# A change to a kernel

A Trainium2 kernel in raw Bass. Each change is traced through the code before it is run; then its result is given, and at the end why.

## The inputs

From the reference program:

~~~python
kernel_name = 'mk_vit_tower_d2_tok_img1024_r4_6803d2'
~~~

The reference program's inputs, by name, type and shape:

~~~text
x: float32 [16, 3, 96, 96]
L0_tok_W: float32 [768, 256]
L0_attn_fwd_Wz: float32 [4, 256, 256]
L0_attn_fwd_bz: float32 [4, 256]
L0_attn_fwd_Wh: float32 [4, 256, 256]
L0_attn_fwd_bh: float32 [4, 256]
L0_attn_bwd_Wz: float32 [4, 256, 256]
L0_attn_bwd_bz: float32 [4, 256]
L0_attn_bwd_Wh: float32 [4, 256, 256]
L0_attn_bwd_bh: float32 [4, 256]
L0_attn_fusion_W: float32 [256, 512]
L0_attn_fusion_b: float32 [256]
L0_attn_ln_gamma: float32 [256]
L0_attn_ln_beta: float32 [256]
L0_ffn_gate_w: float32 [8, 256]
L0_ffn_gate_up_proj: float32 [8, 2048, 256]
L0_ffn_down_proj: float32 [8, 256, 1024]
L1_attn_wq: float32 [8, 256, 64]
L1_attn_wk: float32 [8, 256, 64]
L1_attn_wv: float32 [8, 256, 64]
L1_attn_wo: float32 [8, 64, 256]
L1_attn_w_lr: float32 [256, 2]
L1_attn_w_target: float32 [256, 256]
L1_attn_w_gates: float32 [256, 8]
L1_attn_rms_w: float32 [256]
L1_ffn_ln1_g: float32 [256]
L1_ffn_ln1_b: float32 [256]
L1_ffn_w1: float32 [1024, 256]
L1_ffn_b1: float32 [1024]
L1_ffn_ln2_g: float32 [1024]
L1_ffn_ln2_b: float32 [1024]
L1_ffn_w2: float32 [256, 1024]
L1_ffn_b2: float32 [256]
~~~

## The kernel

This version passes the check below. Parts that the changes do not touch are left out, as marked.

~~~python
from contextlib import ExitStack
import concourse.bass as bass
from concourse import mybir
F32 = mybir.dt.float32
F32R = mybir.dt.float32r
ALU = mybir.AluOpType
ACT = mybir.ActivationFunctionType
AX_X = mybir.AxisListType.X
P = 128
B, S = 16, 36
T = B * S
H = 256
KH = H // P
NT = T // 2
TT = 96
JT = NT // TT
FLAT = 768
KF = FLAT // P
L = 4
UNITS = 4
STEPS = L * UNITS
E = 8
I = 1024
KI = I // P
HEADS, DH = 8, 64
AT = 2 * S
NAT = T // AT
EPS = 1e-5
RMS_EPS = 1.1920928955078125e-07
MASKED = -1e30
C = 192
CT = C // TT
PASSES = T // C
RUNS = (E, E * (PASSES - 1))
ROW = H + 1 + E
SPARE = C
NX = 3
V_BZ, V_BH, V_GAM, V_BET, V_FB, V_RMS = 0, 16, 32, 34, 36, 38
V_L1G, V_L1B, V_B1, V_GB2, V_B2, V_N = 40, 42, 44, 52, 68, 70
LN_IN = 0
LN_GRU = 2
LN_MOE = 18
LN_ATT = 20
LN_MLP = 22
LN_OUT = 24
LN_ALL = 24
def tower(nc, patches, w_tok, w_gru, w_fus, vecs, w_gate, w_up, w_down, w_qkv, w_gates, w_o, w_1, w_2, slots, mixed, out):
    with ExitStack() as ctx:
        def sb(name, shape, dt=F32):
            return ctx.enter_context(nc.sbuf_tensor(name, shape, dt))
        def sem(name):
            return ctx.enter_context(nc.semaphore(name))
        bank = ctx.enter_context(nc.psum_tensor("bank", [P, 8, 512], F32))
# ... lines 54 to 57 left out
        vec = sb("vec", [P, V_N])
        wr = sb("wr", [P, KH, E])
        wqkv = xp[:].rearrange("p k t -> p (k t)")[:, 0:KH * 3 * HEADS * DH].rearrange("p (k n) -> p k n", k=KH)
        wga = sb("wga", [P, KH, HEADS])
        wo = wt[:, 0:4, :]
# ... lines 63 to 66 left out
        ones = sb("ones", [P, P])
# ... lines 68 to 79 left out
        xn = sb("xn", [P, KH, T])
# ... lines 81 to 98 left out
        s_load = {n: sem("s_load_" + n) for n in
                  ("wg0", "wg1", "wg2", "wg3", "wf", "vec", "wr", "wqkv", "wga", "wo", "w1", "w2")}
# ... lines 101 to 115 left out
        s_norm = sem("s_norm")
        s_aff = sem("s_aff")
# ... lines 118 to 124 left out
        s_v = sem("s_v")
        chain = [0]
        def link(dve, ins):
            chain[0] += 1
            ins.then_inc(s_v, 1)
            dve.wait_ge(s_v, chain[0])
        def bias_column(s):
            l, _, d, _ = unit(s)
            return (l * 2 + d) * 2
        def both(x):
            return x[:].rearrange("p k t -> p (k t)")
        def unit(s):
            return s // UNITS, s % UNITS, s % 2, (s % UNITS) // 2
        def spread_bank(i):
            return 5 + i % 2
        def spreads(i):
            return i + 1 if i < LN_MOE else i - 1
        def mean_bank(i):
            if i == LN_MOE - 1:
                return 3
            if LN_GRU <= i < LN_MOE:
                return 7
            return 6 + i % 2
        def stat_bank(i):
            if LN_GRU <= i < LN_MOE or i % 2 == 0 or i >= LN_OUT:
                return 4
            return 6
        def half(n):
            return slice(n * NT, (n + 1) * NT)
        def ln_source(i):
            if LN_GRU <= i < LN_MOE:
                return yy[(i - LN_GRU) % UNITS]
            return h[:, :, half(i % 2)]
        def ln_target(i):
            if LN_GRU <= i < LN_MOE:
                return yy[(i - LN_GRU) % UNITS]
            return xn[:, :, half(i % 2)]
        def affine_count(i):
            return max(0, min(i + 1, LN_MOE - UNITS) - LN_GRU) + max(0, i + 1 - LN_ATT)
        wgf = wg[:].rearrange("p l d g k n -> p (l d g k n)")
# ... lines 165 to 171 left out
        before = sb("before", [TT, TT]); not_before = sb("not_before", [TT, TT], mybir.dt.bfloat16)
# ... lines 173 to 191 left out
        NAMES = ("turn", "xg", "gu", "sig", "act", "dmm", "yt", "yp", "yw")
# ... lines 193 to 200 left out
        qt, kt = [x[:].rearrange("p u k t -> p (u k t)").rearrange("p (m t) -> p m t", t=T) for x in (gru_x, gru_y)]
        vt = wdn2[0:AT].rearrange("p i k n -> p (i k n)").rearrange("p (t n) -> p t n", t=NAT)
        ot = wgf[:, 4 * T:8 * T].rearrange("p (m t) -> p m t", t=T)
        gex = sb("gex", [AT, NAT, HEADS])
        sc, pt = [[x[0:AT].rearrange("p k t -> p (k t)").rearrange("p (e t) -> p e t", t=AT) for x in b]
                  for b in (zz + tt[:1], aa)]
        NSC = len(sc)
        rmax = [sb(f"rmax{i}", [AT, HEADS]) for i in range(2)]; rsum = sb("rsum", [AT, HEADS]); rden = sb("rden", [AT, HEADS])
        s_qk = sem("s_qk"); s_qkc = sem("s_qkc"); s_vg = sem("s_vg"); s_vgc = sem("s_vgc"); s_ge = sem("s_ge")
        s_sc = sem("s_sc"); s_scf = sem("s_scf"); s_ex = sem("s_ex"); s_pn = sem("s_pn")
        s_ptp = sem("s_ptp"); s_pt = sem("s_pt"); s_o = sem("s_o"); s_oc = sem("s_oc")
        s_wo = sem("s_wo"); s_ha = sem("s_ha")
        q1 = arena[:, 0:2048].rearrange("p (k n) -> p k n", k=KH)
        q2 = arena[:, 2048:4096].rearrange("p (k n) -> p k n", k=KI)
        w1 = wup[1][:, 0, :].rearrange("p (k n) -> p k n", k=KH)
        w2 = wup[1][:, 1, :].rearrange("p (k n) -> p k n", k=KI)
        qtmp = wup[0]
        asum = sb("asum", [P, 2]); ws = sb("ws", [P, 2]); wsi = sb("wsi", [P, 2])
        OUTWARD = {2: (0,), 3: (1,), 5: (2,), 6: (3,), 8: (4,), 9: (5,), 10: (6,), 12: (7,)}
# ... lines 220 to 223 left out
        vh = sb("vh", [P, KI, 2], F32R); vl = sb("vl", [P, KI, 2], F32R)
        gb = sb("gb", [P, KH, 2]); gbn = sb("gbn", [P, KH])
        s_gb = sem("s_gb"); s_mg = sem("s_mg")
# ... lines 227 to 229 left out
        s_abs = sem("s_abs"); s_absp = sem("s_absp"); s_q2 = sem("s_q2")
# ... lines 231 to 234 left out
        def _(sp):
            for k in range(KF):
                sp.dma_start(wt[:, k, :], w_tok[k * P:(k + 1) * P, :]).then_inc(s_in[k], 16)
                sp.dma_start(xp[:, k, :], patches[k * P:(k + 1) * P, :]).then_inc(s_in[k], 16)
            sp.dma_start(vec[:], vecs).then_inc(s_load["vec"], 16)
            for l in range(L):
                sp.dma_start(wg[:, l], w_gru[l].rearrange("d g (k p) n -> p d g k n", p=P)).then_inc(s_load[f"wg{l}"], 16)
                if l == 0:
                    sp.dma_start(wf[:], w_fus.rearrange("(k p) n -> p k n", p=P)).then_inc(s_load["wf"], 16)
            sp.dma_start(wr[:], w_gate.rearrange("(k p) n -> p k n", p=P)).then_inc(s_load["wr"], 16)
            sp.wait_ge(s_empty, 3)
            for u in range(CT):
# ... lines 247 to 250 left out
            def up_load(c, x):
                if x >= 2:
                    sp.wait_ge(ps[c]["gu"], (x - 1) * KI)
                sp.dma_start(wup[x % 2][:], w_up[x % E].rearrange("(k p) n -> p k n", p=P)).then_inc(s_upw[c][x % 2], 16)
            def down_load(c, x):
                if x >= 2:
                    sp.wait_ge(ps[c]["dmm"], x - 1)
                sp.dma_start(wdn[x % 2], w_down[x % E].rearrange("(k p) n -> p k n", p=P)).then_inc(s_dnw[c][x % 2], 16)
            def rows_load(c, x):
                if x >= NX:
                    sp.wait_ge(ps[c]["yw"], x - NX + 1)
                for u in range(CT):
                    at = x % E * T + (c + x // E) * C + u * TT
                    sp.dma_start(xs[x % NX][:, u, :], slots[at:at + TT, :]).then_inc(s_rows[c][x % NX], 16)
# ... lines 265 to 326 left out
            def power(i):
                pool.wait_ge(s_ve, i + 1)
                if 2 <= i < LN_MOE or i >= LN_MLP:
                    pool.wait_ge(s_bc, spreads(i - 2))
                n = i - LN_MOE
                root = rmoe[:, n * JT:(n + 1) * JT] if 0 <= n < 2 else rm[i % 2][:, 0:3]
                pool.tensor_tensor(root, ve[i % 2][:], half_neg[0:TT, :], ALU.pow).then_inc(s_pow, 1)
            for i in range(2):
                power(LN_IN + i)
            def edge(s):
                at = 0 if s % 2 == 0 else S - 1
                pool.wait_ge(s_clip, s + 1)
                pool.memset(ac[:, at::S], 0.0).then_inc(s_edge, 1)
# ... lines 340 to 401 left out
        def _(pe):
            def stay_warm(count, b=7, rows=P):
                for _ in range(count):
                    pe.matmul(bank[0:rows, b, 0:NT], zero16[:, 0:rows], zero16[:], start=True, stop=True)
            def ln_mean(i, src):
                for k in range(KH):
                    last = pe.matmul(bank[:, mean_bank(i), 0:NT], avg[:], src[:, k, :], start=(k == 0), stop=(k == KH - 1))
                last.then_inc(s_mean, 1)
            def ln_square(i):
                added = LN_GRU <= i < LN_MOE - 2
                if added:
                    pe.wait_ge(s_pre, i - LN_GRU + 1)
                else:
                    pe.wait_ge(s_sq, i + 1)
                if i >= 1:
                    pe.wait_ge(s_ve, i)
                for j in range(JT):
                    for k in range(1 if added else KH):
                        last = pe.matmul(bank[0:TT, stat_bank(i), j:j + 1], sq[i % 2][:, k, j * TT:(j + 1) * TT], mean_h[:],
                                         start=(k == 0), stop=(added or k == KH - 1))
                last.then_inc(s_st, 1)
            def out_sums(i):
                pe.wait_ge(s_stc, i - LN_OUT)
                for c, src in enumerate((ysum[i % 2], sq[i % 2][:, 0, :])):
                    for j in range(JT):
                        last = pe.matmul(bank[0:TT, 4, c * JT + j:c * JT + j + 1], src[:, j * TT:(j + 1) * TT], mean_i[:],
                                         start=True, stop=True)
                last.then_inc(s_st, 1)
            def ln_spread(i):
                pe.wait_ge((s_pow if i < LN_OUT else s_rm), i + 1 if i < LN_OUT else i - LN_OUT + 1)
                if i >= 2 and not LN_ATT <= i < LN_MLP:
                    pe.wait_ge(s_norm, spreads(i - 1 if i > LN_OUT else i - 2))
                for c in range(1 if i < LN_OUT else 2):
                    b = spread_bank(i) if i < LN_OUT else 5 + c
                    for j in range(JT):
                        last = pe.transpose(bank[:, b, j * TT:(j + 1) * TT],
                                            rm[i % 2][:, c * JT + j:c * JT + j + 1].broadcast_to([TT, P]), ident[0:TT, 0:TT])
                last.then_inc(s_bc, 1)
            def shift_bias(m):
                pe.wait_ge(s_load["wf"], 16)
                pe.wait_ge(s_load["vec"], 16)
                for k in range(4):
                    last = pe.matmul(bank[:, 3, m:m + 1], wf[:, k, m * P:(m + 1) * P], vec[:, V_BET + k % 2:V_BET + k % 2 + 1],
                                     start=(k == 0), stop=(k == 3))
                last.then_inc(s_wb, 1)
            def ln_pair(i, ready, step=1):
                for n in range(2):
                    pe.wait_ge(ready, (n + 1) * step)
                    ln_mean(i + n, h[:, :, half(n)])
                stay_warm(8, 4)
                ln_square(i)
                if i == LN_IN:
                    shift_bias(0)
                else:
                    stay_warm(4, 5)
                pe.wait_ge(s_cen, i + 2)
                ln_square(i + 1)
                if i == LN_IN:
                    shift_bias(1)
                else:
                    stay_warm(5, 5)
                ln_spread(i)
                ln_spread(i + 1)
                stay_warm(10, 4)
# ... lines 466 to 545 left out
            def logits(n):
                pe.wait_ge(s_cen, LN_MOE + n + 1)
                for j in range(n * JT, (n + 1) * JT):
                    for k in range(KH):
                        last = pe.matmul(bank[0:TT, 5, j * E:(j + 1) * E], xn[:, k, j * TT:(j + 1) * TT], wr[:, k, :],
                                         start=(k == 0), stop=(k == KH - 1))
                last.then_inc(s_logit, 1)
# ... lines 553 to 661 left out
            ln_pair(LN_ATT, s_add)
            pe.wait_ge(s_load["wqkv"], 16)
            pe.wait_ge(s_load["wga"], 16)
            for q in range(16):
                n, c, m = q // 8, q % 8 // 4, q % 4
                if q % 8 == 0:
                    pe.wait_ge(s_aff, affine_count(LN_ATT + n))
                if q == 2:
                    pe.wait_ge(s_norm, spreads(LN_ATT + 1))
                if q >= 4:
                    pe.wait_ge(s_qkc, q - 3)
                for k in range(KH):
                    last = pe.matmul(bank[:, q % 4, 0:NT], wqkv[:, k, c * 512 + m * P:c * 512 + (m + 1) * P],
                                     xn[:, k, half(n)], start=(k == 0), stop=(k == KH - 1))
                last.then_inc(s_qk, 1)
            pe.wait_ge(s_qkc, 16)
            pe.wait_ge(s_abs, 2)
            pe.matmul(bank[:, 7, 0:2], ones[:], asum[:], start=True, stop=True).then_inc(s_absp, 1)
            for t in range(NAT):
                if t >= 2:
                    pe.wait_ge(s_vgc, t - 1)
                for k in range(KH):
                    pe.matmul(bank[0:AT, 2 * (t % 2), :], xn[:, k, t * AT:(t + 1) * AT], wqkv[:, k, 1024:1536],
                              start=(k == 0), stop=(k == KH - 1))
                for k in range(KH):
                    last = pe.matmul(bank[0:AT, 2 * (t % 2) + 1, 0:HEADS], xn[:, k, t * AT:(t + 1) * AT], wga[:, k, :],
                                     start=(k == 0), stop=(k == KH - 1))
                last.then_inc(s_vg, 1)
            pe.wait_ge(s_vgc, NAT)
            pe.wait_ge(s_ge, NAT)
            def scores(t):
                b = (0, 5)[t % 2]
                if t >= 2:
                    pe.wait_ge(s_scf, t - 1)
                    stay_warm(7, b, AT)
                for o in range(2):
                    pe.matmul(bank[0:AT, b + o, 0:4 * AT], identb[:], cmask4[:], start=True, stop=False,
                              skip_group_check=True)
                for e in range(HEADS):
                    r = slice(64 * (e % 2), 64 * (e % 2) + 64)
                    last = pe.matmul(bank[0:AT, b + e % 2, (e // 2) * AT:(e // 2 + 1) * AT],
                                     qt[r, e // 2, t * AT:(t + 1) * AT], kt[r, e // 2, t * AT:(t + 1) * AT],
                                     start=False, stop=True, skip_group_check=True)
                last.then_inc(s_sc, 1)
            def turn(t):
                pe.wait_ge(s_pn, t + 1)
                if t >= 1:
                    pe.wait_ge(s_pt, t)
                for e in range(HEADS):
                    last = pe.transpose(bank[0:AT, 2 + e // 4, (e % 4) * AT:(e % 4 + 1) * AT],
                                        sc[t % NSC][:, e, :], ident[0:AT, 0:AT])
                last.then_inc(s_ptp, 1)
            def values(t):
                pe.wait_ge(s_pt, t + 1)
                if t >= 2:
                    pe.wait_ge(s_oc, t - 1)
                if t == 1:
                    pe.wait_ge(s_gb, 1)
                for e in range(HEADS):
                    r = slice(64 * (e % 2), 64 * (e % 2) + 64)
                    last = pe.matmul(bank[r, (4, 7)[t % 2], (e // 2) * AT:(e // 2 + 1) * AT],
                                     vt[:, t, e * DH:(e + 1) * DH], pt[t % 2][:, (e % 2) * 4 + e // 2, :],
                                     start=True, stop=True)
                last.then_inc(s_o, 1)
            def project(n):
                pe.wait_ge(s_load["wo"], 16)
                pe.wait_ge(s_oc, (n + 1) * NAT // 2)
                for m in range(KH):
                    for k in range(4):
                        last = pe.matmul(bank[:, 2 * n + m, 0:NT], wo[:, k, m * P:(m + 1) * P],
                                         ot[:, k, half(n)], start=(k == 0), stop=(k == 3))
                last.then_inc(s_wo, 1)
            scores(0)
            scores(1)
            pe.wait_ge(s_q2, 1)
            for m in range(KH):
                for k in range(KI):
                    stay_warm(1, 2)
                    for part in (vh, vl):
                        last = pe.matmul(bank[:, 7, 2 * m:2 * m + 2], q2[:, k, m * P:(m + 1) * P], part[:, k, :],
                                         start=(k == 0 and part is vh), stop=(k == KI - 1 and part is vl))
            last.then_inc(s_gbp, 1)
            stay_warm(10, 2)
            for t in range(NAT):
                if t + 2 < NAT:
                    scores(t + 2)
                else:
                    pe.wait_ge(s_scf, t + 1)
                    stay_warm(7, (0, 5)[t % 2], AT)
                if t >= 1:
                    values(t - 1)
                turn(t)
                if t == NAT - 2:
                    project(0)
            stay_warm(6, 5)
            values(NAT - 1)
            pe.wait_ge(s_ha, 1)
            ln_mean(LN_MLP, h[:, :, half(0)])
            project(1)
            pe.wait_ge(s_oc, NAT)
            ln_square(LN_MLP)
            pe.wait_ge(s_ha, 2)
            ln_mean(LN_MLP + 1, h[:, :, half(1)])
            ln_spread(LN_MLP)
            stay_warm(8, 4)
            pe.wait_ge(s_cen, LN_MLP + 2)
            ln_square(LN_MLP + 1)
            stay_warm(9, 4)
            ln_spread(LN_MLP + 1)
            stay_warm(10, 4)
            def hidden(q):
                n, m = q // KI, q % KI
                if m == 0:
                    pe.wait_ge(s_xs, n + 1)
                if q >= 2:
                    pe.wait_ge(s_gel, q - 1)
                for k in range(KH):
                    for part in (xh[n], xl[n]):
                        last = pe.matmul(bank[:, m % 2, 0:NT], q1[:, k, m * P:(m + 1) * P], part[:, k, :],
                                         start=(k == 0 and part is xh[n]), stop=(k == KH - 1 and part is xl[n]))
                last.then_inc(s_u, 1)
            def outward(q):
# ... lines 784 to 787 left out
                if q == 0:
                    pe.wait_ge(s_norm, spreads(LN_MLP + 1))
                if q == KI:
                    pe.wait_ge(s_norm, spreads(LN_OUT))
                for m in range(KH):
                    last = pe.matmul(bank[:, 2 + m, 0:NT], w2[:, k, m * P:(m + 1) * P], gy[n][:, k, :],
# ... lines 794 to 796 left out
            def close(n):
                pe.wait_ge(s_acc, (n + 1) * (KI - 1))
                pe.wait_ge(s_accy, (n + 1) * (KI - 1))
                out_sums(LN_OUT + n)
# ... lines 801 to 826 left out
        def _(sc_):
            def squares(i):
                sc_.wait_ge(s_cen, i + 1)
                if i >= 2:
                    sc_.wait_ge(s_st, i - 1)
                sc_.activation(sq[i % 2][:], ln_target(i), ACT.Square).then_inc(s_sq, 1)
# ... lines 833 to 888 left out
            def turned(c, x):
                sc_.wait_ge(ps[c]["turn"], x + 1)
                if x >= 2:
                    sc_.wait_ge(ps[c]["gu"], (x - 1) * KI)
                sc_.activation(xg[x % 2], bank[:, 6, 0:KH * C].rearrange("p (k t) -> p k t", t=C), ACT.Copy)\
                   .then_inc(ps[c]["xg"], 1)
            def copy_down(c, x):
                sc_.wait_ge(ps[c]["dmm"], x + 1)
                if x >= 1:
                    sc_.wait_ge(ps[c]["yp"], x)
                sc_.activation(down_out[:], bank[:, 7, 0:KH * C].rearrange("p (k t) -> p k t", t=C), ACT.Copy)\
                   .then_inc(ps[c]["yt"], 1)
            def sigmoids(c, x, chunks):
                for m in chunks:
                    sc_.wait_ge(ps[c]["gu"], x * KI + m + 1)
                    if x * KI + m >= 2:
                        sc_.wait_ge(ps[c]["act"], x * KI + m - 1)
                    sc_.activation(sg[m % 2], bank[:, 2 + m % 4, 0:C], ACT.Sigmoid).then_inc(ps[c]["sig"], 1)
                    if m == 5 and 1 <= x < RUNS[c] - 1:
                        turned(c, x + 1)
# ... lines 909 to 927 left out
            for n in range(2):
                affine(LN_ATT + n, V_RMS, None)
            sc_.wait_ge(s_load["w1"], 16)
            sc_.wait_ge(s_load["w2"], 16)
            sc_.activation(qtmp[:, 0, :], w1.rearrange("p k n -> p (k n)"), ACT.Abs,
                           accum_out=asum[:, 0:1]).then_inc(s_abs, 1)
            sc_.activation(qtmp[:, 1, :], w2.rearrange("p k n -> p (k n)"), ACT.Abs,
                           accum_out=asum[:, 1:2]).then_inc(s_abs, 1)
            for q in range(16):
                n, c, m = q // 8, q % 8 // 4, q % 4
                sc_.wait_ge(s_qk, q + 1)
                sc_.activation((qt, kt)[c][:, m, half(n)], bank[:, q % 4, 0:NT], ACT.Copy,
                               scale=DH ** -0.5 if c == 0 else 1.0).then_inc(s_qkc, 1)
            for t in range(NAT):
                sc_.wait_ge(s_vg, t + 1)
                sc_.activation(gex[:, t, :], bank[0:AT, 2 * (t % 2) + 1, 0:HEADS], ACT.Exp, scale=-1.0).then_inc(s_ge, 1)
                sc_.activation(vt[:, t, :], bank[0:AT, 2 * (t % 2), :], ACT.Copy).then_inc(s_vgc, 1)
            def keep_out(t):
                sc_.wait_ge(s_o, t + 1)
                sc_.activation(ot[:, :, t * AT:(t + 1) * AT],
                               bank[:, (4, 7)[t % 2], 0:4 * AT].rearrange("p (e t) -> p e t", e=4),
                               ACT.Copy).then_inc(s_oc, 1)
            for t in range(NAT + 1):
                if t < NAT:
                    sc_.wait_ge(s_scf, t + 1)
                    sc_.activation(sc[t % NSC][:], sc[t % NSC][:], ACT.Exp).then_inc(s_ex, 1)
                if t >= 1:
                    sc_.wait_ge(s_ptp, t)
                    if t >= 3:
                        sc_.wait_ge(s_o, t - 2)
                    sc_.activation(pt[(t - 1) % 2][:].rearrange("p (b e) t -> p b (e t)", b=2),
                                   bank[0:AT, 2:4, 0:4 * AT], ACT.Copy).then_inc(s_pt, 1)
                if t >= 2:
                    keep_out(t - 2)
            keep_out(NAT - 1)
            squares(LN_MLP)
            squares(LN_MLP + 1)
# ... lines 965 to 967 left out
            def mean_part(n):
                sc_.wait_ge(s_gb, 1)
                sc_.wait_ge(s_bc, spreads(LN_OUT + n))
                for m in range(KH):
                    last = sc_.activation((zz, tt)[n][1][:, m, :], bank[:, 6, 0:NT], ACT.Identity, scale=gb[:, m, 0:1],
                                          bias=gbn[:, m:m + 1])
                last.then_inc(s_mg, 1)
            for n in range(2):
                for m in range(KI):
# ... lines 977 to 980 left out
                    sc_.activation(gy[n][:, m, :], bank[:, m % 2, 0:NT], ACT.Gelu, scale=wsi[:, 0:1],
                                   bias=vec[:, V_B1 + m:V_B1 + m + 1]).then_inc(s_gel, 1)
                    sc_.wait_ge(s_gel, q + 1)
                    sc_.activation(gsq[n][:, m, :], gy[n][:, m, :], ACT.Square).then_inc(s_gsq, 1)
            mean_part(1)
            for t in range(6):
                sc_.wait_ge(s_tr, t + 1)
                sc_.activation(oc[:, t, :], bank[0:TT, t % 2, 0:H], ACT.Copy).then_inc(s_trc, 1)
        @block.vector
        def _(dve):
            dve.memset(ones[:], 1.0).then_inc(s_vconst, 1)
            dve.memset(mean_h[:], 1.0 / H).then_inc(s_vconst, 1)
            dve.memset(mean_i[:], 1.0 / I).then_inc(s_vconst, 1)
            dve.memset(avg[:], 1.0 / H).then_inc(s_vconst, 1)
            dve.memset(asum[:], 0.0).then_inc(s_vconst, 1)
            dve.wait_ge(s_load["vec"], 16)
            dve.tensor_scalar(nbz[:], vec[:, V_BZ:V_BZ + 16], -1.0, None, ALU.mult).then_inc(s_vconst, 1)
            def out_var(i):
                stat_, msq_, var_, ve_ = (x[i % 2] for x in (stat, msq, var, ve))
                dve.wait_ge(s_st, i + 1)
                dve.tensor_copy(stat_[:], bank[0:TT, 4, 0:6]).then_inc(s_stc, 1)
                dve.wait_ge(s_stc, i - LN_OUT + 1)
                link(dve, dve.tensor_tensor(msq_[:], stat_[:, 0:3], stat_[:, 0:3], ALU.mult))
                link(dve, dve.tensor_tensor(var_[:], stat_[:, 3:6], msq_[:], ALU.subtract))
                dve.tensor_scalar(ve_[:], var_[:], 0.0, EPS, ALU.max, ALU.add).then_inc(s_ve, 1)
            def out_root(i):
                x = rm[i % 2]
                dve.wait_ge(s_pow, i + 1)
                dve.tensor_tensor(x[:, 3:6], stat[i % 2][:, 0:3], x[:, 0:3], ALU.mult).then_inc(s_rm, 1)
            def wide(b):
                return bank[:, b:b + 1, 0:NT].broadcast_to([P, KH, NT])
            def ln_center(i):
                dve.wait_ge(s_mean, i + 1)
                dve.tensor_tensor(ln_target(i), ln_source(i), wide(mean_bank(i)), ALU.subtract).then_inc(s_cen, 1)
            def ln_eps(i):
                e2 = {LN_ATT: RMS_EPS, LN_MLP: EPS}.get(i - i % 2)
                gain, shift = (1.0, EPS) if e2 is None else (1.0 + e2, e2 * EPS)
                dve.wait_ge(s_st, i + 1)
                if i >= 2:
                    dve.wait_ge(s_pow, i - 1)
                dve.tensor_scalar(ve[i % 2][:], bank[0:TT, stat_bank(i), 0:3], gain, shift, ALU.mult, ALU.add).then_inc(s_ve, 1)
            def ln_norm(i):
                dve.wait_ge(s_bc, spreads(i))
                dve.tensor_tensor(ln_target(i), ln_target(i), wide(spread_bank(i)), ALU.mult).then_inc(s_norm, 1)
            def ln_pair(i):
                for n in range(2):
                    ln_center(i + n)
                for n in range(2):
                    ln_eps(i + n)
                for n in range(2):
                    ln_norm(i + n)
# ... lines 1032 to 1048 left out
            def candidate(s):
                dve.wait_ge(s_gt, s + 1)
                if s >= 2:
                    dve.wait_ge(s_scan, s - 1)
                dve.scalar_tensor_tensor(out=zz[s % 2][:], in0=aa[s % 2][:], scalar=1.0, in1=tt[s % 2][:], op0=ALU.subtract,
                                         op1=ALU.mult).then_inc(s_nb, 1)
            def recur(s):
                b, y = zz[s % 2], yy[s % UNITS]
                dve.wait_ge(s_nb, s + 1)
                dve.wait_ge(s_edge, s + 1)
                to = y if s < UNITS else b
                rev = slice(None) if s % 2 == 0 else slice(None, None, -1)
                dve.tensor_tensor_scan(both(to)[:, rev], ac[:, rev], both(b)[:, rev], 0.0,
                                       ALU.mult, ALU.subtract).then_inc(s_scan, 1)
            def residual(s):
                if s >= UNITS:
                    dve.wait_ge(s_scan, s + 1)
                    dve.wait_ge(s_aff, s - 3)
                    dve.tensor_tensor(yy[s % UNITS][:], zz[s % 2][:], xx[s % UNITS], ALU.add).then_inc(s_y, 1)
            def clip(s):
                dve.wait_ge(s_gz, s + 1)
                if s >= 1:
                    dve.wait_ge(s_scan, s)
                dve.tensor_scalar(ac, both(aa[s % 2]), 1e-8, 1.0, ALU.max, ALU.min).then_inc(s_clip, 1)
# ... lines 1073 to 1095 left out
            def add_fused(n):
                dve.wait_ge(s_fus, n + 1)
                for m in range(KH):
                    last = dve.scalar_tensor_tensor(out=h[:, m, half(n)], in0=bank[:, 2 * n + m, 0:NT],
                                                    scalar=fbias[:, m:m + 1], in1=h[:, m, half(n)],
                                                    op0=ALU.add, op1=ALU.add)
                last.then_inc(s_hf, 1)
# ... lines 1103 to 1108 left out
            def over(x):
                return x[:].rearrange("p (o j) -> p o j", o=1).broadcast_to([TT, E, 6])
            def by_tile(x):
                return x.rearrange("p e j -> p j e")
# ... lines 1113 to 1145 left out
            with nc.allow_low_precision(reason="row numbers: whole, below 4608"):
                dve.tensor_reduce(place[:], dest[:].rearrange("p c e j -> p c j e"), AX_X, ALU.add).then_inc(s_place, 1)
            link(dve, dve.scalar_tensor_tensor(out=seat0[:], in0=keys[:, 0, :], scalar=1.0, in1=msk[:, 0, :],
                                               op0=ALU.add, op1=ALU.mult))
            dve.wait_ge(s_id, 2)
            for j in range(6):
                dve.tensor_scalar(first[:, j, :], seat_row, seat0[:, j:j + 1], None, ALU.is_equal).then_inc(s_first, 1)
            link(dve, dve.tensor_reduce(rone[:], bank[0:1, 7, 6 * E:7 * E], AX_X, ALU.max))
            dve.tensor_scalar(flag[:], rone[:], float(C) + 0.5, None, ALU.is_gt).then_inc(s_flag, 1)
            def activate(c, x, chunks=range(KI)):
                i = x % 2
                if 0 in chunks and x >= 2:
                    dve.wait_ge(ps[c]["dmm"], x - 1)
                for m in chunks:
                    dve.wait_ge(ps[c]["sig"], x * KI + m + 1)
                    dve.tensor_tensor(gt[m % 2], bank[:, 2 + m % 4, 0:C], sg[m % 2], ALU.mult).then_inc(s_vact[c], 1)
                    dve.wait_ge(s_vact[c], x * KI + m + 1)
                    dve.tensor_tensor(act[i][:, m, :], bank[:, 2 + m % 4, 256:256 + C], gt[m % 2],
                                      ALU.mult).then_inc(ps[c]["act"], 1)
            def weigh(c, x):
                i = x % 2
# ... lines 1167 to 1176 left out
            def experts(c):
                activate(c, 0)
                for x in range(1, RUNS[c]):
                    activate(c, x, range(3))
                    weigh(c, x - 1)
                    activate(c, x, range(3, KI))
                weigh(c, RUNS[c] - 1)
# ... lines 1184 to 1192 left out
                    last = dve.tensor_tensor(h[:, m, half(n)], bank[:, 2 * m + n, 0:NT], h[:, m, half(n)], ALU.add)
                last.then_inc(s_add, 1)
            ln_pair(LN_ATT)
            dve.wait_ge(s_absp, 1)
            link(dve, dve.tensor_scalar(wsi[:], bank[:, 7, 0:2], 1.0 / (H * I), 1e-5, ALU.mult, ALU.max))
            link(dve, dve.reciprocal(ws[:], wsi[:]))
            link(dve, dve.reciprocal(wsi[:], ws[:]))
            for c, (w, q) in enumerate(((w1, q1), (w2, q2))):
                flat = w.rearrange("p k n -> p (k n)")
                dve.tensor_scalar(qtmp[:, 0, :], flat, ws[:, c:c + 1], -0.5, ALU.mult, ALU.is_lt).then_inc(s_v, 1)
                dve.tensor_scalar(qtmp[:, 1, :], flat, ws[:, c:c + 1], 0.5, ALU.mult, ALU.is_gt).then_inc(s_v, 1)
                chain[0] += 2
                dve.wait_ge(s_v, chain[0])
                ins = dve.tensor_tensor(q[:].rearrange("p k n -> p (k n)"), qtmp[:, 1, :], qtmp[:, 0, :], ALU.subtract)
                link(dve, ins)
            gbv = vec[:, V_GB2:V_GB2 + 16].rearrange("p (k c) -> p k c", c=2)
            link(dve, dve.tensor_copy(vh[:], gbv))
            dve.tensor_tensor(vl[:], gbv, vh[:].bitcast(F32), ALU.subtract).then_inc(s_q2, 1)
            def softmax_in(t):
                dve.wait_ge(s_sc, t + 1)
                if t >= NSC:
                    dve.wait_ge(s_ptp, t - NSC + 1)
                x, b = sc[t % NSC], (0, 5)[t % 2]
                s4 = bank[0:AT, b:b + 2, 0:4 * AT].rearrange("p b (e t) -> p b e t", e=4)
                link(dve, dve.tensor_reduce(rmax[t % 2][:].rearrange("p (b e) -> p b e", b=2), s4, AX_X, ALU.max))
                dve.tensor_tensor(x.rearrange("p (b e) t -> p b e t", b=2), s4,
                                  rmax[t % 2][:].rearrange("p (b e o) -> p b e o", b=2, o=1).broadcast_to([AT, 2, 4, AT]),
                                  ALU.subtract).then_inc(s_scf, 1)
            def softmax_out(t):
                x = sc[t % NSC]
                dve.wait_ge(s_ex, t + 1)
                link(dve, dve.tensor_reduce(rsum[:], x[:], AX_X, ALU.add))
                link(dve, dve.scalar_tensor_tensor(out=rden[:], in0=gex[:, t, :], scalar=1.0, in1=rsum[:],
                                                   op0=ALU.add, op1=ALU.mult))
                link(dve, dve.reciprocal(rden[:], rden[:]))
                dve.tensor_tensor(x[:], x[:], rden[:].rearrange("p (e o) -> p e o", o=1).broadcast_to([AT, HEADS, AT]),
                                  ALU.mult).then_inc(s_pn, 1)
            softmax_in(0)
            for t in range(NAT):
                if t + 1 < NAT:
                    softmax_in(t + 1)
                softmax_out(t)
                if t == 0:
                    dve.wait_ge(s_gbp, 1)
                    link(dve, dve.tensor_scalar(gb[:], bank[:, 7, 0:4].rearrange("p (m c) -> p m c", c=2), wsi[:, 1:2],
                                                None, ALU.mult))
                    for m in range(KH):
                        link(dve, dve.tensor_tensor(gb[:, m, 1:2], gb[:, m, 1:2], vec[:, V_B2 + m:V_B2 + m + 1], ALU.add))
                    dve.tensor_scalar(gbn[:], gb[:, :, 1], -1.0, None, ALU.mult).then_inc(s_gb, 1)
            def add_attention(n):
                dve.wait_ge(s_wo, n + 1)
                dve.tensor_tensor(h[:, :, half(n)], bank[:, 2 * n:2 * n + 2, 0:NT], h[:, :, half(n)],
                                  ALU.add).then_inc(s_ha, 1)
            def split_rows(n):
                dve.wait_ge(s_aff, affine_count(LN_MLP + n))
                link(dve, dve.tensor_copy(xh[n], xn[:, :, half(n)]))
                dve.tensor_tensor(xl[n], xn[:, :, half(n)], xh[n].bitcast(F32), ALU.subtract).then_inc(s_xs, 1)
            add_attention(0)
            ln_center(LN_MLP)
# ... lines 1252 to 1256 left out
            split_rows(0)
            ln_norm(LN_MLP + 1)
            split_rows(1)
            def sum_hidden(q):
                n, k = q // KI, q % KI
                if k == 0:
                    return
                to, i = ysum[n], LN_OUT + n
                dve.wait_ge(s_gel, q + 1)
                if k == 1:
                    dve.wait_ge(s_st, i - 1)
                else:
                    dve.wait_ge(s_accy, n * (KI - 1) + k - 1)
                dve.tensor_tensor(to, gy[n][:, 0, :] if k == 1 else to, gy[n][:, k, :], ALU.add).then_inc(s_accy, 1)
            def take_product(n):
                dve.wait_ge(s_w2, n + 1)
                dve.wait_ge(s_bc, spreads(LN_OUT + n))
                tmp, root = zz[0] if n == 0 else tt[0], aa[n]
                link(dve, dve.tensor_copy(root[:, 0, :], bank[:, 5, 0:NT]))
                dve.scalar_tensor_tensor(out=tmp[:], in0=bank[:, 2:4, 0:NT], scalar=wsi[:, 1:2],
                                         in1=root[:, 0:1, :].broadcast_to([P, KH, NT]), op0=ALU.mult,
                                         op1=ALU.mult).then_inc(s_norm, 1)
            def close(n):
                tmp, tmp2 = (zz, tt)[n]
                dve.wait_ge(s_norm, spreads(LN_OUT + n))
                dve.wait_ge(s_mg, n + 1)
                link(dve, dve.tensor_tensor(tmp[:], tmp[:], tmp2[:], ALU.subtract))
                dve.tensor_tensor(h[:, :, half(n)], h[:, :, half(n)], tmp[:], ALU.add).then_inc(s_fin, 1)
            for q in range(2 * KI):
                sum_hidden(q)
# ... lines 1287 to 1296 left out
def kernel(**inputs):
# ... lines 1298 to 1303 left out
    def cols(v):
        return v.reshape(-1, P).T
# ... lines 1306 to 1321 left out
    slots = nc.dram_tensor("slots", (E * T, ROW), F32).ap()
    mixed = nc.dram_tensor("mixed", (T + SPARE, H), F32).ap()
    args = [nc.dram_tensor(k, v.shape, mybir.dt.from_np(v.dtype), kind="ExternalInput").ap() for k, v in arrays.items()]
    out = nc.dram_tensor("tower_out", (T, H), F32, kind="ExternalOutput").ap()
# ... lines 1326 to 1329 left out
~~~

## The check

Each version is built for the chip and then run in the instruction-level simulator with its race detector on. The run must end, and the outputs must be finite and agree with the reference within bounds. A version can fail by a data race, a semaphore race, a deadlock, NaN or inf, wrong values, a read of memory that it has not written, or a refusal by the build. The simulator fills memory that was never written with NaN and refuses most reads of bytes that still belong to an earlier tile.

## Change 1, to the kernel above

~~~diff
--- before.py
+++ after.py
@@ -28,6 +28,7 @@
 EPS = 1e-5
 RMS_EPS = 1.1920928955078125e-07
 MASKED = -1e30
+GATE_COL = 320
 C = 192
 CT = C // TT
 PASSES = T // C
@@ -149,6 +150,8 @@
             if LN_GRU <= i < LN_MOE or i % 2 == 0 or i >= LN_OUT:
                 return 4
             return 6
+        def head_bank(q):
+            return (2, 3, 4, 7)[q % 4] if q < 8 else (7, 4)[q % 2]
         def half(n):
             return slice(n * NT, (n + 1) * NT)
         def ln_source(i):
@@ -662,38 +665,41 @@
             ln_pair(LN_ATT, s_add)
             pe.wait_ge(s_load["wqkv"], 16)
             pe.wait_ge(s_load["wga"], 16)
-            for q in range(16):
+            def heads(q):
                 n, c, m = q // 8, q % 8 // 4, q % 4
                 if q % 8 == 0:
                     pe.wait_ge(s_aff, affine_count(LN_ATT + n))
                 if q == 2:
                     pe.wait_ge(s_norm, spreads(LN_ATT + 1))
-                if q >= 4:
+                if q in (8, 12):
+                    pe.wait_ge(s_vgc, q // 4 - 1)
+                if q >= 8:
+                    pe.wait_ge(s_qkc, q - 1)
+                elif q >= 4:
                     pe.wait_ge(s_qkc, q - 3)
                 for k in range(KH):
-                    last = pe.matmul(bank[:, q % 4, 0:NT], wqkv[:, k, c * 512 + m * P:c * 512 + (m + 1) * P],
+                    last = pe.matmul(bank[:, head_bank(q), 0:NT], wqkv[:, k, c * 512 + m * P:c * 512 + (m + 1) * P],
                                      xn[:, k, half(n)], start=(k == 0), stop=(k == KH - 1))
                 last.then_inc(s_qk, 1)
-            pe.wait_ge(s_qkc, 16)
-            pe.wait_ge(s_abs, 2)
-            pe.matmul(bank[:, 7, 0:2], ones[:], asum[:], start=True, stop=True).then_inc(s_absp, 1)
-            for t in range(NAT):
-                if t >= 2:
-                    pe.wait_ge(s_vgc, t - 1)
+            def tokens(t):
+                pe.wait_ge(s_qkc, (8, 11)[t] if t < 2 else 16)
+                if t >= 1:
+                    pe.wait_ge(s_vgc, t)
                 for k in range(KH):
-                    pe.matmul(bank[0:AT, 2 * (t % 2), :], xn[:, k, t * AT:(t + 1) * AT], wqkv[:, k, 1024:1536],
+                    pe.matmul(bank[0:AT, 7, :], xn[:, k, t * AT:(t + 1) * AT], wqkv[:, k, 1024:1536],
                               start=(k == 0), stop=(k == KH - 1))
                 for k in range(KH):
-                    last = pe.matmul(bank[0:AT, 2 * (t % 2) + 1, 0:HEADS], xn[:, k, t * AT:(t + 1) * AT], wga[:, k, :],
-                                     start=(k == 0), stop=(k == KH - 1))
+                    last = pe.matmul(bank[0:AT, 4, GATE_COL:GATE_COL + HEADS], xn[:, k, t * AT:(t + 1) * AT], wga[:, k, :],
+                                     start=(k == 0), stop=(k == KH - 1), skip_group_check=True)
                 last.then_inc(s_vg, 1)
-            pe.wait_ge(s_vgc, NAT)
-            pe.wait_ge(s_ge, NAT)
             def scores(t):
                 b = (0, 5)[t % 2]
                 if t >= 2:
                     pe.wait_ge(s_scf, t - 1)
-                    stay_warm(7, b, AT)
+                if t == 0 or t == NAT // 2:
+                    pe.wait_ge(s_qkc, 8 if t == 0 else 16)
+                if t == 1:
+                    pe.wait_ge(s_norm, spreads(LN_ATT + 1))
                 for o in range(2):
                     pe.matmul(bank[0:AT, b + o, 0:4 * AT], identb[:], cmask4[:], start=True, stop=False,
                               skip_group_check=True)
@@ -713,60 +719,69 @@
                 last.then_inc(s_ptp, 1)
             def values(t):
                 pe.wait_ge(s_pt, t + 1)
-                if t >= 2:
-                    pe.wait_ge(s_oc, t - 1)
-                if t == 1:
-                    pe.wait_ge(s_gb, 1)
+                pe.wait_ge(s_vgc, t + 1)
+                if t >= 1:
+                    pe.wait_ge(s_oc, t)
+                else:
+                    pe.wait_ge(s_qkc, 16)
                 for e in range(HEADS):
                     r = slice(64 * (e % 2), 64 * (e % 2) + 64)
-                    last = pe.matmul(bank[r, (4, 7)[t % 2], (e // 2) * AT:(e // 2 + 1) * AT],
+                    last = pe.matmul(bank[r, 4, (e // 2) * AT:(e // 2 + 1) * AT],
                                      vt[:, t, e * DH:(e + 1) * DH], pt[t % 2][:, (e % 2) * 4 + e // 2, :],
                                      start=True, stop=True)
                 last.then_inc(s_o, 1)
-            def project(n):
-                pe.wait_ge(s_load["wo"], 16)
-                pe.wait_ge(s_oc, (n + 1) * NAT // 2)
-                for m in range(KH):
-                    for k in range(4):
-                        last = pe.matmul(bank[:, 2 * n + m, 0:NT], wo[:, k, m * P:(m + 1) * P],
-                                         ot[:, k, half(n)], start=(k == 0), stop=(k == 3))
-                last.then_inc(s_wo, 1)
+            def project(n, m):
+                if m == 0:
+                    pe.wait_ge(s_load["wo"], 16)
+                    pe.wait_ge(s_oc, (n + 1) * NAT // 2)
+                    pe.wait_ge(s_scf, NAT - 1)
+                for k in range(4):
+                    last = pe.matmul(bank[:, 2 * n + m, 0:NT], wo[:, k, m * P:(m + 1) * P],
+                                     ot[:, k, half(n)], start=(k == 0), stop=(k == 3))
+                if m == KH - 1:
+                    last.then_inc(s_wo, 1)
+            def shift_products(m):
+                pe.wait_ge(s_q2, 1)
+                for k in range(KI):
+                    for part in (vh, vl):
+                        last = pe.matmul(bank[:, 7, GATE_COL + 2 * m:GATE_COL + 2 * m + 2], q2[:, k, m * P:(m + 1) * P],
+                                         part[:, k, :], start=(k == 0 and part is vh), stop=(k == KI - 1 and part is vl))
+                if m == KH - 1:
+                    last.then_inc(s_gbp, 1)
+            for q in range(8):
+                heads(q)
+            pe.wait_ge(s_abs, 2)
+            pe.matmul(bank[:, 0, GATE_COL:GATE_COL + 2], ones[:], asum[:], start=True, stop=True).then_inc(s_absp, 1)
             scores(0)
             scores(1)
-            pe.wait_ge(s_q2, 1)
-            for m in range(KH):
-                for k in range(KI):
-                    stay_warm(1, 2)
-                    for part in (vh, vl):
-                        last = pe.matmul(bank[:, 7, 2 * m:2 * m + 2], q2[:, k, m * P:(m + 1) * P], part[:, k, :],
-                                         start=(k == 0 and part is vh), stop=(k == KI - 1 and part is vl))
-            last.then_inc(s_gbp, 1)
-            stay_warm(10, 2)
+            tokens(0)
             for t in range(NAT):
+                if t < 2:
+                    for q in range(8 + 4 * t, 12 + 4 * t):
+                        heads(q)
                 if t + 2 < NAT:
                     scores(t + 2)
                 else:
-                    pe.wait_ge(s_scf, t + 1)
-                    stay_warm(7, (0, 5)[t % 2], AT)
+                    project(0, t + 2 - NAT)
                 if t >= 1:
                     values(t - 1)
+                if t + 1 < NAT:
+                    tokens(t + 1)
                 turn(t)
-                if t == NAT - 2:
-                    project(0)
-            stay_warm(6, 5)
-            values(NAT - 1)
             pe.wait_ge(s_ha, 1)
             ln_mean(LN_MLP, h[:, :, half(0)])
-            project(1)
+            values(NAT - 1)
+            for m in range(KH):
+                project(1, m)
             pe.wait_ge(s_oc, NAT)
             ln_square(LN_MLP)
             pe.wait_ge(s_ha, 2)
             ln_mean(LN_MLP + 1, h[:, :, half(1)])
             ln_spread(LN_MLP)
-            stay_warm(8, 4)
             pe.wait_ge(s_cen, LN_MLP + 2)
+            shift_products(0)
             ln_square(LN_MLP + 1)
-            stay_warm(9, 4)
+            shift_products(1)
             ln_spread(LN_MLP + 1)
             stay_warm(10, 4)
             def hidden(q):
@@ -933,32 +948,45 @@
                            accum_out=asum[:, 0:1]).then_inc(s_abs, 1)
             sc_.activation(qtmp[:, 1, :], w2.rearrange("p k n -> p (k n)"), ACT.Abs,
                            accum_out=asum[:, 1:2]).then_inc(s_abs, 1)
-            for q in range(16):
+            def keep_heads(q):
                 n, c, m = q // 8, q % 8 // 4, q % 4
                 sc_.wait_ge(s_qk, q + 1)
-                sc_.activation((qt, kt)[c][:, m, half(n)], bank[:, q % 4, 0:NT], ACT.Copy,
+                sc_.activation((qt, kt)[c][:, m, half(n)], bank[:, head_bank(q), 0:NT], ACT.Copy,
                                scale=DH ** -0.5 if c == 0 else 1.0).then_inc(s_qkc, 1)
-            for t in range(NAT):
+            def keep_tokens(t):
                 sc_.wait_ge(s_vg, t + 1)
-                sc_.activation(gex[:, t, :], bank[0:AT, 2 * (t % 2) + 1, 0:HEADS], ACT.Exp, scale=-1.0).then_inc(s_ge, 1)
-                sc_.activation(vt[:, t, :], bank[0:AT, 2 * (t % 2), :], ACT.Copy).then_inc(s_vgc, 1)
+                sc_.activation(gex[:, t, :], bank[0:AT, 4, GATE_COL:GATE_COL + HEADS], ACT.Exp, scale=-1.0).then_inc(s_ge, 1)
+                sc_.activation(vt[:, t, :], bank[0:AT, 7, :], ACT.Copy).then_inc(s_vgc, 1)
+            def exponents(t):
+                sc_.wait_ge(s_scf, t + 1)
+                sc_.activation(sc[t % NSC][:], sc[t % NSC][:], ACT.Exp).then_inc(s_ex, 1)
+            def keep_turned(t):
+                sc_.wait_ge(s_ptp, t + 1)
+                if t >= 2:
+                    sc_.wait_ge(s_o, t - 1)
+                sc_.activation(pt[t % 2][:].rearrange("p (b e) t -> p b (e t)", b=2),
+                               bank[0:AT, 2:4, 0:4 * AT], ACT.Copy).then_inc(s_pt, 1)
             def keep_out(t):
                 sc_.wait_ge(s_o, t + 1)
                 sc_.activation(ot[:, :, t * AT:(t + 1) * AT],
-                               bank[:, (4, 7)[t % 2], 0:4 * AT].rearrange("p (e t) -> p e t", e=4),
+                               bank[:, 4, 0:4 * AT].rearrange("p (e t) -> p e t", e=4),
                                ACT.Copy).then_inc(s_oc, 1)
-            for t in range(NAT + 1):
-                if t < NAT:
-                    sc_.wait_ge(s_scf, t + 1)
-                    sc_.activation(sc[t % NSC][:], sc[t % NSC][:], ACT.Exp).then_inc(s_ex, 1)
+            for q in range(8):
+                keep_heads(q)
+            exponents(0)
+            keep_tokens(0)
+            exponents(1)
+            for t in range(NAT):
+                if t < 2:
+                    for q in range(8 + 4 * t, 12 + 4 * t):
+                        keep_heads(q)
                 if t >= 1:
-                    sc_.wait_ge(s_ptp, t)
-                    if t >= 3:
-                        sc_.wait_ge(s_o, t - 2)
-                    sc_.activation(pt[(t - 1) % 2][:].rearrange("p (b e) t -> p b (e t)", b=2),
-                                   bank[0:AT, 2:4, 0:4 * AT], ACT.Copy).then_inc(s_pt, 1)
-                if t >= 2:
-                    keep_out(t - 2)
+                    keep_out(t - 1)
+                if t + 1 < NAT:
+                    keep_tokens(t + 1)
+                if t + 2 < NAT:
+                    exponents(t + 2)
+                keep_turned(t)
             keep_out(NAT - 1)
             squares(LN_MLP)
             squares(LN_MLP + 1)
@@ -1193,21 +1221,30 @@
                     last = dve.tensor_tensor(h[:, m, half(n)], bank[:, 2 * m + n, 0:NT], h[:, m, half(n)], ALU.add)
                 last.then_inc(s_add, 1)
             ln_pair(LN_ATT)
-            dve.wait_ge(s_absp, 1)
-            link(dve, dve.tensor_scalar(wsi[:], bank[:, 7, 0:2], 1.0 / (H * I), 1e-5, ALU.mult, ALU.max))
-            link(dve, dve.reciprocal(ws[:], wsi[:]))
-            link(dve, dve.reciprocal(wsi[:], ws[:]))
-            for c, (w, q) in enumerate(((w1, q1), (w2, q2))):
+            def ternary_scale():
+                dve.wait_ge(s_absp, 1)
+                link(dve, dve.tensor_scalar(wsi[:], bank[:, 0, GATE_COL:GATE_COL + 2], 1.0 / (H * I), 1e-5, ALU.mult, ALU.max))
+                link(dve, dve.reciprocal(ws[:], wsi[:]))
+                link(dve, dve.reciprocal(wsi[:], ws[:]))
+            def ternary(c):
+                w, q = ((w1, q1), (w2, q2))[c]
                 flat = w.rearrange("p k n -> p (k n)")
                 dve.tensor_scalar(qtmp[:, 0, :], flat, ws[:, c:c + 1], -0.5, ALU.mult, ALU.is_lt).then_inc(s_v, 1)
                 dve.tensor_scalar(qtmp[:, 1, :], flat, ws[:, c:c + 1], 0.5, ALU.mult, ALU.is_gt).then_inc(s_v, 1)
                 chain[0] += 2
                 dve.wait_ge(s_v, chain[0])
-                ins = dve.tensor_tensor(q[:].rearrange("p k n -> p (k n)"), qtmp[:, 1, :], qtmp[:, 0, :], ALU.subtract)
-                link(dve, ins)
-            gbv = vec[:, V_GB2:V_GB2 + 16].rearrange("p (k c) -> p k c", c=2)
-            link(dve, dve.tensor_copy(vh[:], gbv))
-            dve.tensor_tensor(vl[:], gbv, vh[:].bitcast(F32), ALU.subtract).then_inc(s_q2, 1)
+                link(dve, dve.tensor_tensor(q[:].rearrange("p k n -> p (k n)"), qtmp[:, 1, :], qtmp[:, 0, :], ALU.subtract))
+            def split_shift():
+                gbv = vec[:, V_GB2:V_GB2 + 16].rearrange("p (k c) -> p k c", c=2)
+                link(dve, dve.tensor_copy(vh[:], gbv))
+                dve.tensor_tensor(vl[:], gbv, vh[:].bitcast(F32), ALU.subtract).then_inc(s_q2, 1)
+            def product_shift():
+                dve.wait_ge(s_gbp, 1)
+                link(dve, dve.tensor_scalar(gb[:], bank[:, 7, GATE_COL:GATE_COL + 4].rearrange("p (m c) -> p m c", c=2),
+                                            wsi[:, 1:2], None, ALU.mult))
+                for m in range(KH):
+                    link(dve, dve.tensor_tensor(gb[:, m, 1:2], gb[:, m, 1:2], vec[:, V_B2 + m:V_B2 + m + 1], ALU.add))
+                dve.tensor_scalar(gbn[:], gb[:, :, 1], -1.0, None, ALU.mult).then_inc(s_gb, 1)
             def softmax_in(t):
                 dve.wait_ge(s_sc, t + 1)
                 if t >= NSC:
@@ -1222,6 +1259,7 @@
                 x = sc[t % NSC]
                 dve.wait_ge(s_ex, t + 1)
                 link(dve, dve.tensor_reduce(rsum[:], x[:], AX_X, ALU.add))
+                dve.wait_ge(s_ge, t + 1)
                 link(dve, dve.scalar_tensor_tensor(out=rden[:], in0=gex[:, t, :], scalar=1.0, in1=rsum[:],
                                                    op0=ALU.add, op1=ALU.mult))
                 link(dve, dve.reciprocal(rden[:], rden[:]))
@@ -1233,12 +1271,11 @@
                     softmax_in(t + 1)
                 softmax_out(t)
                 if t == 0:
-                    dve.wait_ge(s_gbp, 1)
-                    link(dve, dve.tensor_scalar(gb[:], bank[:, 7, 0:4].rearrange("p (m c) -> p m c", c=2), wsi[:, 1:2],
-                                                None, ALU.mult))
-                    for m in range(KH):
-                        link(dve, dve.tensor_tensor(gb[:, m, 1:2], gb[:, m, 1:2], vec[:, V_B2 + m:V_B2 + m + 1], ALU.add))
-                    dve.tensor_scalar(gbn[:], gb[:, :, 1], -1.0, None, ALU.mult).then_inc(s_gb, 1)
+                    ternary_scale()
+                if t < 2:
+                    ternary(t)
+                if t == 1:
+                    split_shift()
             def add_attention(n):
                 dve.wait_ge(s_wo, n + 1)
                 dve.tensor_tensor(h[:, :, half(n)], bank[:, 2 * n:2 * n + 2, 0:NT], h[:, :, half(n)],
@@ -1257,6 +1294,7 @@
             split_rows(0)
             ln_norm(LN_MLP + 1)
             split_rows(1)
+            product_shift()
             def sum_hidden(q):
                 n, k = q // KI, q % KI
                 if k == 0:
~~~

### Trace

1. Hunks in order.
- `GATE_COL = 320`: a column offset in banks 0, 4, 7.
- `head_bank(q)`: banks 2, 3, 4, 7 for q<8; 7, 4 alternating for q≥8.
- PE `heads`, `tokens`: V goes to bank 7, gates to bank 4 columns 320:328; `s_qkc`/`s_vgc` waits rewritten; the `s_vgc NAT` and `s_ge NAT` waits are removed.
- PE `scores`: `stay_warm` removed; `s_qkc`, `s_norm` waits added.
- PE `values`: always bank 4; the `s_gb` wait is removed.
- PE `project(n, m)`, `shift_products` (bank 7, 320:324); the `asum` matmul moves to bank 0, 320:322; new issue order.
- ACT: copies split into functions and reordered.
- DVE: `ternary_scale` reads bank 0, 320:322 after `softmax_out(0)`; `ternary`, `split_shift`, `product_shift` moved; `s_ge` wait added.

2. Numbers: T=576, NT=288, AT=72, NAT=8, 4·AT=288. `sc` is built from `zz + tt[:1]` with `zz` indexed `s % 2`, so NSC=3.
PE: heads0-7, asum, scores0, scores1, tokens0 | heads8-11, scores2, tokens1, turn0 | heads12-15, scores3, values0, tokens2, turn1 | scores4, values1, tokens3, turn2 | ...
ACT: kh0-7, exp0, kt0, exp1 | kh8-11, kt1, exp2, turned0 | kh12-15, out0, kt2, exp3, turned1 | ...
DVE: in0 | in1, out0, ternary_scale, ternary0 | in2, out1, ternary1, split_shift | in3, out2 | ...

3. Does the first trip deadlock? exp0 needs `s_scf` 1 from in0, which needs scores0, which needs `s_qkc` 8. kt0 follows tokens0. out0 needs `s_ex` 1 and `s_ge` 1, both given. heads8 waits `s_vgc` 1 (kt0) and `s_qkc` 7. kh8 sits behind exp1, which needs in1 and scores1, both earlier. heads10 waits `s_qkc` 9 (kh8). scores2 waits `s_scf` 1. tokens1 waits `s_qkc` 11. ACT runs kt1, then exp2, which needs `s_scf` 3 from in2; in2 needs `s_sc` 3 and has no `s_ptp` wait since 2<NSC. turn0 needs `s_pn` 1. All are reachable.

4. Second trip and later: heads12 waits `s_vgc` 2 (kt1) and `s_qkc` 11. kh12 comes after turned0, which needs `s_ptp` 1 from turn0, issued before heads12. scores3 waits `s_scf` 2. values0 waits `s_pt` 1 and `s_qkc` 16, given by kh15. exp3 needs in3, waiting `s_ptp` 3−3+1=1 and sitting behind DVE out1, which needs `s_ge` 2 (kt1). In general exp(t+2) needs turn(t−1), issued the trip before. At t=6, project(0,0) waits `s_oc` 4 and `s_scf` 7 (in6, needing scores6 from trip 4 and `s_ptp` 4). At the end `s_ha` 1 needs `s_wo` 1 from project(0,1) in trip 7. No cycle appears.

5. Bank 0, the sum of absolute weights. The write is `pe.matmul(bank[:, 0, GATE_COL:GATE_COL + 2], ones[:], asum[:], ...).then_inc(s_absp, 1)`. Next come the `scores(0)` matmuls into banks 0 and 1, columns 0:288. These cover neither column 320 nor 321; the Trainium skill, "PSUM — Partial Sum Buffer", states that a first matmul clears only written-bits, so the data at 320:322 survives. The values read are therefore right.

6. When does the read happen relative to later writes of bank 0? The read is `dve.tensor_scalar(wsi[:], bank[:, 0, GATE_COL:GATE_COL + 2], ...)`, on all 128 partitions, after in0, in1 and out0 in the DVE stream.
- scores0 completed before in0 began (`s_sc` 1), so it is ordered before the read.
- scores2 has b=(0,5)[0]=0 and writes `bank[0:AT, 0, 0:288]`. Its only wait is `pe.wait_ge(s_scf, t - 1)` = `s_scf` 1, given by in0.
- PE's other waits in this trip before scores2: heads8 `s_aff`, `s_vgc` 1, `s_qkc` 7; heads9-11 `s_qkc` 8, 9, 10. `s_qkc` 9 comes from kh8, which follows exp1 and so `s_scf` 2 (in1). PE thus knows that DVE finished in1.
- ternary_scale comes after in1 and out0. It increments only `s_v`, which only DVE waits on. No PE wait before scores2 covers it.
- The reverse order: ternary_scale waits `s_absp` 1. Before it DVE saw `s_sc` 2, `s_ex` 1, `s_ge` 1. `s_sc` 3 is first awaited in in2, after ternary0.
So the read and the scores2 writes are unordered in both directions. The columns are disjoint (320:322 against 0:288), but the same Trainium skill page states that two engines on one bank × quadrant collide even at disjoint columns, and that PSUM must be guarded by bank, not by address. Partitions 0:72 share quadrants 0 to 2 with the 128-partition read. This is a PSUM bank conflict. In time the two also sit close: out0 is released by kt0's gate Exp, and heads8-11 then scores2 by kt0's copy.

7. Banks 7 and 4 among heads and tokens. heads3 and 7 use bank 7; heads7 waits `s_qkc` 4 (kh3). tokens0 waits `s_qkc` 8. heads8 (bank 7) and heads9 (bank 4) follow `s_vgc` 1. That increment is on the V copy, issued after the gate Exp of bank 4 on ACT. The Trainium skill, "PSUM — Partial Sum Buffer", calls ScalarE's queue strict FIFO, which gives start order; completion order is not stated there, so this edge is likely but unproven.
tokens1 waits `s_qkc` 11, which covers kh10 (bank 7). Its gate matmuls write `bank[0:AT, 4, 320:328]`, while kh11 reads `bank[:, head_bank(11), 0:NT]`, bank 4, and gives `s_qkc` 12. The other wait is `s_vgc` 1. Between heads11 and tokens1 lies only scores2 with `s_scf` 1. The PE write to bank 4 and ACT's read of bank 4 are unordered: a second bank conflict, again at disjoint columns.

8. values and gates in bank 4. values0 writes columns 0:288 and increments `s_o` 1; keep_out0 reads them. tokens2 follows values0 on PE, waiting `s_qkc` 16 and `s_vgc` 2, with no `s_oc` wait. Its gate matmuls write bank 4 while keep_out0 may be reading it. The same holds for tokens(t+1) against keep_out(t−1) through t=6: `s_vgc` t+1 comes from kt(t), which precedes out(t−1) on ACT. A third conflict, repeated six times. values(t) against out(t−1) is closed by `pe.wait_ge(s_oc, t)`.

9. Remaining places. turn0 into banks 2, 3 follows `s_qkc` 8. project(0,·) into banks 0, 1 follows `s_scf` 7, covering in6. project(1,·) into banks 2, 3 follows values7's `s_pt` 8. scores4 reads the second half of qt and kt after `s_qkc` 16. scores1 into banks 5, 6 waits `s_norm`. shift_products into bank 7 follows `s_cen` LN_MLP+2, covering the mean read there. The first `wsi` read in Gelu follows `s_xs` through `split_rows`. No new SBUF tensors are added. The allocation of `arena` and the body of `affine` are left out.

10. Weighing. No deadlock was found, and the bytes read are written before use. Three unordered cross-engine pairs share a PSUM bank on every schedule: DVE's bank 0 read against scores2, met first; kh11 against tokens1; keep_out against tokens(t+1). All touch disjoint columns, so a pass would need a detector that tracks bytes only. The check counts bank conflicts as races, so the forecast is a data race.

Verdict before the run: it fails with a data race (chance of passing: 15 in 100).

### Result

The version failed with a data race.

~~~text
PsumBankConflict: PSUM bank conflict (core 0): PE WRITE(bank) and the earlier DVE READ(bank) both use PSUM bank 0, partitions 0-31, and nothing orders them: the earlier instruction is DVE instruction #340 and engine PE is only synchronized with DVE instructions through #335.
Prior Instruction I-6430 : DVE TensorScalarPtr wait:S[s_absp]>=1 out=[dt.float32@wsi_set:[[2, 128], [1, 2]]] in=[dt.float32@bank_set+320:[[4096, 128], [1, 2]], 0.000003814697265625, 0.00001] op0=AluOpType.mult reverse0=False op1=AluOpType.max reverse1=False apply_transpose=False is_tensor_scalar_addr=False is_scalar_tensor_tensor=False is_tensor_tensor_scan=False negate_second_output=False  update:S[s_v]++1
Current Instruction I-3298 :  PE Matmult wait:S[s_scf]>=1 out=[dt.float32@bank_set:[[4096, 72], [1, 288]]] in=[dt.bfloat16@cmask4_set:[[288, 72], [1, 288]], dt.bfloat16@identb_set:[[72, 72], [1, 72]]] start_tensor_calc=True stop_tensor_calc=False tile_size=(128, 128) tile_position=(0, 0) 
~~~

## Trying a fix

Step 6 found this: Matmult I-3298 is `scores(2)` on bank 0, DVE #340 the `ternary_scale` read, outside #335, the end of `softmax_in(1)`. That read must precede `softmax_in(1)`. Steps 7 and 8 name the same slip in bank 4; `tokens` lacks `s_qkc` 12 and `s_oc`.

~~~diff
--- before.py
+++ after.py
@@ -683,5 +683,7 @@
                 last.then_inc(s_qk, 1)
             def tokens(t):
-                pe.wait_ge(s_qkc, (8, 11)[t] if t < 2 else 16)
+                pe.wait_ge(s_qkc, (8, 12)[t] if t < 2 else 16)
+                if t >= 2:
+                    pe.wait_ge(s_oc, t - 1)
                 if t >= 1:
                     pe.wait_ge(s_vgc, t)
@@ -1267,10 +1269,9 @@
                                   ALU.mult).then_inc(s_pn, 1)
             softmax_in(0)
+            ternary_scale()
             for t in range(NAT):
                 if t + 1 < NAT:
                     softmax_in(t + 1)
                 softmax_out(t)
-                if t == 0:
-                    ternary_scale()
                 if t < 2:
                     ternary(t)
~~~

The bank 0 read now follows `scores(0)` through `s_sc` 1 and precedes `s_scf` 2, which PE learns through `s_qkc` 9 before `scores(2)`. The new waits in `tokens` need kh11 and `keep_out(t - 2)`, whose producers precede them on PE, so no cycle appears. The remaining risk is `product_shift`: left-out PE lines may touch bank 7 while it reads there. A pass is likely. Chance of passing: 74 in 100.

The patched version passed the check.

The pass bears out the three reordered pairs together; no run tested either edit alone, nor the patched version on a chip. It cures the fault, keeping the change. "That read must precede" is too strong: a PE wait on the read's own semaphore would also serve. The new `tokens` waits also hold back the V matmuls, which write only bank 7; for that bank the old `s_qkc` 11 was enough in `tokens(1)`, and the new waits could stand before the gate matmuls. The forecast's bank 7 risk guessed at left-out lines.

## Why change 1 failed

The deciding rule is the one that step 6 applies: accesses by two engines to one bank × quadrant that nothing orders are a PSUM bank conflict whatever the columns. On a chip an overlap raises `PSUM_COLLISION` and can corrupt the read, so a chip is exposed too (not run).

In the original kernel the sum was read from bank 7, and bank 7's next write waited on `s_q2`, which DVE increments after that read.

The trace in hindsight. Step 6 decided it. Steps 7 and 8 also hold by the code: `tokens(1)` lacked an edge from kh11, and `tokens(t + 1)` lacked one from `keep_out(t - 1)` for t = 1 to 6. No run reported these two, since the check stopped first and the patched version closed them beforehand.

Step 10's doubt about a detector that tracks bytes only is settled: this one tracks banks. Step 7's doubt on ScalarE completion order is settled for the check alone: the patched version keeps the edge from the gate Exp to `heads(9)` through `s_vgc` 1, and passed. Step 9 rested partly on left-out lines for `s_cen` and the Gelu wait.

To carry over. When a small result is parked in spare columns of a PSUM bank, list every access that another engine makes to that bank × quadrant, and for each pair find a wait that orders one side after the other. A write comes after the read if it waits on something that the reader's own completion, or a later ordered instruction, satisfies. Disjoint columns give no protection within one bank × quadrant.
